# A change to a kernel

A Trainium2 kernel in raw Bass. Each change is traced through the code before it is run; then its result is given, and at the end why.

## The inputs

From the reference program:

~~~python
kernel_name = 'mk_seq_preln_d1_jaxref_r8_15c86d'
~~~

The reference program's inputs, by name, type and shape:

~~~text
L0_attn_x: float32 [32, 256, 128]
L0_attn_W_hg: float32 [384, 128]
L0_attn_b_hg: float32 [384]
L0_attn_W_out: float32 [128, 192]
L0_attn_b_out: float32 [128]
L0_attn_h0: float32 [192]
L0_ffn_ln1_g: float32 [128]
L0_ffn_ln1_b: float32 [128]
L0_ffn_ln2_g: float32 [128]
L0_ffn_ln2_b: float32 [128]
L0_ffn_Wq: float32 [128, 128]
L0_ffn_Wk: float32 [128, 128]
L0_ffn_Wv: float32 [128, 128]
L0_ffn_Wo: float32 [128, 128]
L0_ffn_Wg: float32 [128, 8]
L0_ffn_W1: float32 [8, 128, 512]
L0_ffn_b1: float32 [8, 512]
L0_ffn_W2: float32 [8, 512, 128]
L0_ffn_b2: float32 [8, 128]
~~~

## The kernel

This version passes the check below. Parts that the changes do not touch are left out, as marked.

~~~python
from contextlib import ExitStack
import numpy as np
import concourse.bass as bass
from concourse import mybir
ALU = mybir.AluOpType
ACT = mybir.ActivationFunctionType
AX = mybir.AxisListType
F32 = mybir.dt.float32
F16 = mybir.dt.float16
I32 = mybir.dt.int32
U32 = mybir.dt.uint32
P = 128
D = 128
NB, SL = 32, 256
T = NB * SL
NT = T // P
NG = NT // 4
NO = NT // 8
DI = 192
HC = DI // 2
HK = 64
NCH = DI // HK
H, DH = 16, 8
NE, F = 8, 512
FC = F // P
BS = 256
SEQ0 = [0, 12, 24, NB]
NP = len(SEQ0) - 1
TILE0 = [q * SL // P for q in SEQ0]
GRP0 = [q // 2 for q in SEQ0]
OCT0 = [q // 4 for q in SEQ0]
BLK0 = [0] + [2 * q * SL // BS + NE - 1 for q in SEQ0[1:-1]]
BLK0.append(BLK0[-1] + 2 * (NB - SEQ0[-2]) * SL // BS + NE - 1)
NBLK = BLK0[-1]
HN = TILE0[1]
TAB0 = [0, 2 * SEQ0[1] * SL // BS - (NE - 1)] + BLK0[2:]
NTAB = max(t1 - t0 for t0, t1 in zip(TAB0, TAB0[1:]))
NCLEAR = -(-NBLK * BS // 512)
EPS = 1e-5
MUL = 32.0
BIG = 3.0e38
C_ID = 0
C_TRI = C_ID + P
C_KEY = C_TRI + P
C_END = C_KEY + NE
def constants():
    c = np.zeros((P, C_END), np.float32)
    c[:, C_ID:C_ID + P] = np.eye(P)
    c[:, C_TRI:C_TRI + P] = np.triu(np.ones((P, P)), 1)
    c[:, C_KEY:C_KEY + NE] = NE - np.arange(NE)
    blocks = np.arange(NBLK, dtype=np.float32)[None]
    edge = np.zeros((4, 4, 2, SL), np.float16)
    edge[:, :, 1, :] = MUL
    return c, edge.reshape(4, -1), blocks
def layer_kernel(nc, x, w_hg, b_hg, w_out, b_out, h0, g1, be1, g2, be2, wq, wk, wv, wo, wg, w1, b1,
                 w2, b2, const, const_sel, const_blk, out):
    x_tok = x.rearrange("b (m p) d -> p (b m) d", p=P)
    out_tok = out.rearrange("b (m p) d -> p (b m) d", p=P)
    xs = nc.dram_tensor("expert_in", (NBLK * BS, 2 * D), F16, kind="Internal").ap()
    ys = nc.dram_tensor("expert_out", (NBLK * BS, D), F32, kind="Internal").ap()
    hl_dram = nc.dram_tensor("qk_parts", (NB, P, 4, SL), F16, kind="Internal").ap()
    ctx = ExitStack()
    with ctx:
        def sb(name, shape, dt=F32):
            return ctx.enter_context(nc.sbuf_tensor(name, shape, dt))
        def sem(name):
            return ctx.enter_context(nc.semaphore(name))
        bank = [ctx.enter_context(nc.psum_tensor(f"bank{k}", [P, 512], F32)) for k in range(8)]
        cst = sb("cst", [P, C_END])
        ident = cst[:, C_ID:C_ID + P]
        blkn = sb("blkn", [1, NBLK])
        ones = sb("ones", [P, P])
        X = sb("X", [P, NT, D])
        HT = sb("HT", [P, T])
        HTS = HT[:, :].bitcast(F16).rearrange("p (c t) -> p c t", c=2)
        MH = HT[:, :].rearrange("p (n d) -> p n d", d=D)
        V32 = MH
        MHL = HT[:, :].bitcast(F16).rearrange("p (n d) -> p n d", d=2 * D)
        Z = sb("Z", [P, NT, D])
        zflat = Z[:, :, :].rearrange("p n d -> p (n d)")
        mom = sb("mom", [P, 8, 6])
        ssum, sdif, sm2, sq = (sb(n, [P, 8]) for n in ("ssum", "sdif", "sm2", "sq"))
        mean = [sb(f"mean{s}", [P, 8]) for s in range(2)]
        vv, rr, nmr = ([sb(f"{n}{s}", [P, 2, 8]) for s in range(2)] for n in ("vv", "rr", "nmr"))
        mhalf = sb("mhalf", [P, 2, 8])
        xh = [sb(f"xh{s}", [P, 8, D]) for s in range(2)]
        bhg = sb("bhg", [P, 2, NCH])
        bh2 = sb("bh2", [P, 2, NCH])
        h0s = sb("h0s", [P, NCH])
        h0g = sb("h0g", [P, NCH])
        ones16 = sb("ones16", [P, P], F16)
        bqkv = sb("bqkv", [P, 3])
        id16 = sb("id16", [P, P], F16)
        aff = sb("aff", [P, 4])
        wos = sb("wos", [P, D])
        wgs = sb("wgs", [P, NE])
        b1s = sb("b1s", [P, NE * FC])
        b2b = sb("b2b", [P, NE, D])
        wst = [sb(f"wst{s}", [P, F]) for s in range(2)]
        w1h, w1l = (sb(n, [P, NE, F], F16) for n in ("w1h", "w1l"))
        w2p = sb("w2p", [P, NE, FC, 2, D], F16)
        QK = [sb(f"QK{s}", [P, 4, 2, SL], F16) for s in range(4)]
        VA = [sb(f"VA{s}", [P, 16, 64]) for s in range(2)]
        arena = sb("arena", [P, 8640])
        at = [0]
        def view(n, dt=F32):
            words = n if dt == F32 else n // 2
            v = arena[:, at[0]:at[0] + words]
            at[0] += words
            assert at[0] <= 8640
            return v if dt == F32 else v.bitcast(dt)
        at[0] = 6976
        whg = view(2 * 2 * DI, F16).rearrange("p (a c) -> p a c", a=2)
        wout = view(NCH * D).rearrange("p (a d) -> p a d", a=NCH)
        bo16 = view(2 * D, F16).rearrange("p (a d) -> p a d", a=2)
        w3 = view(3 * D).rearrange("p (a d) -> p a d", a=3)
        w3h, w3l = (view(3 * D, F16).rearrange("p (a d) -> p a d", a=3) for _ in range(2))
        at[0] = 0
        def gate_view(k, s):
            return zflat[:, (3 * k + s) * 512:(3 * k + s + 1) * 512]
        zg, ag, sh, gv = ([gate_view(k, s) for s in range(3)] for k in range(4))
        whg_in = zflat[:, 6144:6144 + 2 * DI]
        w3_in = zflat[:, 6528:6528 + 3 * D].rearrange("p (a d) -> p a d", a=3)
        bo32 = zflat[:, 6912:6912 + D]
        bo_hi = zflat[:, 7040:7040 + D // 2].bitcast(F16)
        ot = [view(NCH * 512).rearrange("p (c t) -> p c t", c=NCH) for _ in range(2)]
        zero = view(512)
        at[0] = 0
        hl = [view(2 * 4 * SL, F16).rearrange("p (b c t) -> p b c t", b=2, c=4) for _ in range(2)]
        htg = [view(2 * 512, F16).rearrange("p (c t) -> p c t", c=2) for _ in range(2)]
        at[0] = 0
        PT = [view(512) for _ in range(8)]
        CT = view(512).rearrange("p (a t) -> p a t", a=2)
        nmax = [view(2 * H).rearrange("p (t h) -> p t h", t=2) for _ in range(2)]
        nmt = [view(SL, F16)[0:H, :] for _ in range(2)]
        rden = view(2 * H).rearrange("p (t h) -> p t h", t=2)
        CN = view(2 * D).rearrange("p (t d) -> p t d", t=2)
        CNT = view(SL)
        at[0] = 0
        MT_last = [view(512) for _ in range(2)]
        at[0] = 5472
        MT = view(512)
        lgs = [view((t1 - t0) * NE) for t0, t1 in zip(TILE0, TILE0[1:])]
        key, oh1, oh2, l2, cum = (view(HN * NE) for _ in range(5))
        by_token = [view(HN) for _ in range(9)]
        w_2, dif = by_token[5:7]
        tot, off, over, endl, shift, room, free, full = (view(NE) for _ in range(8))
        cnts, begs, nblk, rows = (view(2 * NE) for _ in range(4))
        endb = view(3 * NE)
        at[0] = 5472 + 512 + NT * NE
        blkc = view(3 * NE * (TAB0[2] - TAB0[1]))[0:1, :]
        assert 3 * NE * (TAB0[2] - TAB0[1]) <= 5 * HN * NE
        blkf = sb("blkf", [1, NTAB])
        blki = sb("blki", [1, NTAB], I32)
        blke = sb("blke", [1, NBLK], I32)
        cntn = sb("cntn", [P, 2 * NE], I32)
        idx = sb("idx", [P, 2, NT], U32)
        wts = sb("wts", [P, 2, NT])
        XT = [wst[q // 2][:, BS * (q % 2):BS * (q % 2) + BS].bitcast(F16).rearrange("p (c t) -> p c t", c=2)
              for q in range(4)]
        at[0] = 1024
        G32 = [view(FC * BS) for _ in range(2)]
        GH, GL = ([QK[s][:, 2 * k:2 * k + 2, :, :].rearrange("p a b t -> p (a b t)") for s in range(4)]
                  for k in range(2))
        YB = [view(2 * D).rearrange("p (h d) -> p h d", h=2) for _ in range(2)]
        at[0] = 0
        gat = [Z, MH]
        ob = [view(4 * D).rearrange("p (n d) -> p n d", n=4) for _ in range(2)]
        cmb = view(4 * D).rearrange("p (n d) -> p n d", n=4)
        const_in = sem("const_in")
        hg_in = sem("hg_in")
        qkv_in = sem("qkv_in")
        bout_in = sem("bout_in")
        params_in = sem("params_in")
        more_in = sem("more_in")
        y_own = sem("y_own")
        x_in = [sem(f"x_in{k}") for k in range(NO)]
        dve_own = sem("dve_own")
        pool_own = sem("pool_own")
        zero_ready = sem("zero_ready")
        rows_clear = sem("rows_clear")
        ones_ready = sem("ones_ready")
        preset = sem("preset")
        bout_ready = sem("bout_ready")
        whg_ready = sem("whg_ready")
        bias_ready = sem("bias_ready")
        w3_perm = sem("w3_perm")
        w3_ready = sem("w3_ready")
        b3_done = sem("b3_done")
        b3_ready = sem("b3_ready")
        h0_sig = sem("h0_sig")
        norm1 = sem("norm1")
        rs1 = sem("rs1")
        nmr1 = sem("nmr1")
        xh1a = sem("xh1a")
        xh1p = sem("xh1p")
        tp1 = sem("tp1")
        xt_hi = sem("xt_hi")
        xt_lo = sem("xt_lo")
        hg_done = sem("hg_done")
        sig_h = sem("sig_h")
        sig_g = sem("sig_g")
        g_ready = sem("g_ready")
        v_ready = sem("v_ready")
        scan_done = sem("scan_done")
        y_done = sem("y_done")
        x1_ready = sem("x1_ready")
        norm3 = sem("norm3")
        rs3 = sem("rs3")
        nmr3 = sem("nmr3")
        xh3 = sem("xh3")
        z_act = sem("z_act")
        z_pool = sem("z_pool")
        tp3 = sem("tp3")
        ht_hi = sem("ht_hi")
        ht_lo = sem("ht_lo")
        edge_in = sem("edge_in")
        qk_zero = sem("qk_zero")
        qkv_done = sem("qkv_done")
        hi_ready = sem("hi_ready")
        lo_ready = sem("lo_ready")
        v3_ready = sem("v3_ready")
        hl_out = [sem(f"hl_out{k}") for k in range(2)]
        qk_in = [sem(f"qk_in{k}") for k in range(4)]
        va_ready = sem("va_ready")
        s_done = sem("s_done")
        max_done = sem("max_done")
        nmt_done = sem("nmt_done")
        nmt_ready = sem("nmt_ready")
        nmt_in = [sem(f"nmt_in{k}") for k in range(4)]
        st_done = sem("st_done")
        exp_done = sem("exp_done")
        pv_done = sem("pv_done")
        ct_ready = sem("ct_ready")
        ctt_done = sem("ctt_done")
        cn_ready = sem("cn_ready")
        cnt_done = sem("cnt_done")
        cnt_ready = sem("cnt_ready")
        wo_done = sem("wo_done")
        x3_ready = sem("x3_ready")
        wst_in = [sem(f"wst_in{k}") for k in range(2)]
        wsplit = sem("wsplit")
        norm5 = sem("norm5")
        rs5 = sem("rs5")
        nmr5 = sem("nmr5")
        st5 = sem("st5")
        ln5_own = sem("ln5_own")
        xh5 = sem("xh5")
        norm_last = sem("norm_last")
        rs_last = sem("rs_last")
        lg_read = sem("lg_read")
        cnt_read = sem("cnt_read")
        xh5a = sem("xh5a")
        xh5d = sem("xh5d")
        tp5 = sem("tp5")
        mt_ready = sem("mt_ready")
        mh_ready = sem("mh_ready")
        base_ready = sem("base_ready")
        lg_done = sem("lg_done")
        tot_ready = sem("tot_ready")
        cnt_sum = sem("cnt_sum")
        dif_ready = sem("dif_ready")
        exp6 = sem("exp6")
        idx_ready = sem("idx_ready")
        tab_ready = sem("tab_ready")
        route_done = sem("route_done")
        scattered = [sem(f"scattered{k}") for k in range(NP)]
        xt_in = [sem(f"xt_in{k}") for k in range(4)]
        x7_ready = sem("x7_ready")
        hi5_ready = sem("hi5_ready")
        b1_done = sem("b1_done")
        b1_added = sem("b1_added")
        w1_own = sem("w1_own")
        id_ready = sem("id_ready")
        up_done = sem("up_done")
        gelu_done = sem("gelu_done")
        gl_ready = sem("gl_ready")
        down_done = sem("down_done")
        yb_ready = sem("yb_ready")
        yb_out = [sem(f"yb_out{k}") for k in range(2)]
        gat_in = [sem(f"gat_in{k}") for k in range(1 + NG - GRP0[1])]
        comb = sem("comb")
        o_out = [sem(f"o_out{k}") for k in range(2)]
        den_ready = sem("den_ready")
        gh_own = sem("gh_own")
        gh_act = sem("gh_act")
        cmb_own = sem("cmb_own")
        NPAR = 24
        ROUTE = [q + 4 for q in SEQ0[1:]]
        ROUTE0 = ROUTE[0]
        LAST = NO - 1
        def stats_at(b):
            return (b - 5) // 4 if b >= 5 and (b - 5) % 4 == 0 and (b - 5) // 4 < LAST else None
        def group_at(b):
            j, g = divmod(b, 4)
            return 2 * j + g if b >= 0 and g < 2 and j < LAST else None
        LEAD = 26
        def flat(ap):
            return ap.rearrange("p a d -> p (a d)")
        def tiles(buf, i):
            return buf[:, 4 * i:4 * i + 4, :]
        def octet(buf, j):
            return buf[:, 8 * j:8 * j + 8, :]
        def used(eng, sem_, n):
            if not isinstance(n, int) or n >= 1:
                eng.wait_ge(sem_, n)
        def part_of(tile):
            return sum(tile >= t for t in TILE0[1:-1])
        def blocks(eng, first, body, next_part=None, begin=1):
            begin = TAB0[1] // 4 - 1 if next_part else begin
            for b in range(first, 4 * begin):
                if next_part and b == TAB0[1] - 7:
                    next_part(1)
                body(b, b % 4)
            end = NBLK // 4 - 2
            cuts = [(TAB0[2] - 7) // 4] if next_part else []
            for p, (r0, r1) in enumerate(zip([begin] + cuts, cuts + [end])):
                if p:
                    next_part(2)
                with eng.Fori(r0, r1) as r:
                    for q in range(4):
                        body(4 * r + q, q)
            for b in range(4 * end, NBLK):
                body(b, b % 4)
        def exists(b):
            return not isinstance(b, int) or 0 <= b < NBLK
        block = ctx.enter_context(nc.Block())
        @block.sync
        def _(sp):
            def load_x(j):
                sp.dma_start(octet(X, j), x_tok[:, 8 * j:8 * j + 8, :]).then_inc(x_in[j], 16)
            def par(dst, src):
                sp.dma_start(dst, src, allow_slow_non_contiguous=True).then_inc(params_in, 16)
            def per_channel(h, col, src):
                for c, lo, hi, u, at_ in ((0, 0, 64, 0, 0), (1, 64, 96, 0, 0), (1, 0, 32, 1, 32), (2, 32, 96, 1, 0)):
                    par(col[64 * h + at_:64 * h + at_ + hi - lo, :, c:c + 1], src[lo:hi, u::2])
            def more(dst, src):
                sp.dma_start(dst, src).then_inc(more_in, 16)
            load_x(0)
            sp.dma_start(cst[:, :], const).then_inc(const_in, 16)
            load_x(1)
            sp.dma_start(whg_in, w_hg).then_inc(hg_in, 16)
            load_x(2)
            load_x(3)
            for k, src in enumerate((wq, wk, wv)):
                sp.dma_start(w3_in[:, k, :], src).then_inc(qkv_in, 16)
            load_x(4)
            load_x(5)
            sp.wait_ge(preset, 2)
            for r in range(4):
                sp.dma_start(bo32[32 * r:32 * r + 1, :], b_out).then_inc(bout_in, 16)
            load_x(6)
            load_x(7)
            for h in range(2):
                par(wout[64 * h:64 * h + 64, :, :], w_out.rearrange("(c r) d -> r c d", r=HK))
                per_channel(h, bhg, b_hg)
                per_channel(h, h0s[:, :].rearrange("p (a c) -> p a c", a=1), h0)
            for k, src in enumerate((g1, be1, g2, be2)):
                par(aff[:, k:k + 1], src)
            par(wos[:, :], wo)
            par(wgs[:, :], wg)
            more(blkn[:, :], const_blk)
            more(b1s[:, :], b1)
            more(b2b[:, :, :], b2.rearrange("(a e) d -> a e d", a=1).broadcast_to([P, NE, D]))
            sp.wait_ge(x_in[NO - 1], 16)
            sp.wait_ge(zero_ready, 1)
            rows = NBLK * BS // P
            xz = xs.rearrange("(p r) d -> p (r d)", r=rows)
            for k in range(NCLEAR):
                w = min(1024, rows * 2 * D - 1024 * k)
                sp.dma_start(xz[:, 1024 * k:1024 * k + w], zero.bitcast(F16)[:, 0:w]).then_inc(rows_clear, 16)
            sp.wait_ge(qk_zero, 4)
            for s in range(4):
                sp.dma_start(QK[s][31::32, :, :, :].rearrange("j g c t -> j (g c t)"), const_sel).then_inc(edge_in, 16)
            def load_qk(n):
                k = n // 2
                sp.wait_ge(hl_out[k % 2], 16 * (k // 2 + 1))
                if n >= 4:
                    sp.wait_ge(st_done, 16 * (n - 4) + 16)
                else:
                    sp.wait_ge(edge_in, 64)
                for r, (q, k) in enumerate(((0, 2), (1, 2), (0, 3))):
                    sp.dma_start(QK[n % 4][r::4, :, :, :], hl_dram[n, :, q:k + 1:k - q, :]
                                 .rearrange("(m g) c t -> m g c t", g=4)).then_inc(qk_in[n % 4], 16)
            for i in range(NG):
                sp.wait_ge(hi_ready, i + 1)
                sp.wait_ge(lo_ready, i + 1)
                sp.dma_start(hl_dram[2 * i:2 * i + 2].rearrange("b p c t -> p b (c t)"),
                             hl[i % 2].rearrange("p b c t -> p b (c t)")).then_inc(hl_out[i % 2], 16)
                if 3 <= i < 6:
                    load_qk(i - 3)
            def load_max(n):
                sp.wait_ge(nmt_ready, n + 1)
                sp.dma_start(QK[n % 4][31::32, :, 0, :], nmt[n % 2])\
                  .then_inc(nmt_in[n % 4], 16)
            def load_weight(k):
                if k >= 2:
                    sp.wait_ge(wsplit, 2 * (k - 1))
                e = k % NE
                if k < NE:
                    sp.dma_start(wst[k % 2][:, :], w1[e]).then_inc(wst_in[k % 2], 16)
                else:
                    sp.dma_start(wst[k % 2][:, :].rearrange("p (c f) -> p c f", c=FC),
                                 w2[e].rearrange("(c f) d -> f c d", f=P)).then_inc(wst_in[k % 2], 16)
            load_max(0)
            for n in range(1, NB):
                if n + 2 < NB:
                    load_qk(n + 2)
                load_max(n)
                if n < 2 * NE:
                    load_weight(n - 1)
                if n == 2 * NE - 1:
                    load_weight(n)
            def store_block(b, s):
                sp.wait_ge(yb_ready, b + 1)
                sp.dma_start(ys[bass.ds(b * BS, BS), :].rearrange("(h p) d -> p h d", p=P), YB[s])\
                  .then_inc(yb_out[s], 16)
            def load_block(b, q):
                sp.dma_start_transpose(XT[q], xs[bass.ds(b * BS, BS), :]).then_inc(xt_in[q], 16)
            def blocks_io(b, q):
                if exists(b + 7):
                    sp.wait_ge(up_done, b + 4)
                    load_block(b + 7, (q + 3) % 4)
                store_block(b, q % 2)
# ... lines 425 to 437 left out
        def _(pool):
            nc.gpsimd.memset(mhalf[:, :, :], -0.5).then_inc(preset, 1)
            def power(j, ready, done, n):
                pool.wait_ge(ready, j + 1)
                nc.gpsimd.tensor_tensor(rr[j % 2][:, 0:n, :], vv[j % 2][:, 0:n, :], mhalf[:, 0:n, :], ALU.pow)\
                    .then_inc(done, 1)
            def scaled(dst, src, j, n, t):
                return nc.gpsimd.tensor_scalar(dst, src, rr[j % 2][:, n, t:t + 1], nmr[j % 2][:, n, t:t + 1],
                                               ALU.mult, ALU.add)
            def power1(j):
                if j >= 2:
                    pool.wait_ge(xh1a, j - 1)
                    pool.wait_ge(xh1p, j - 1)
                power(j, norm1, rs1, 1)
            def normed1(j):
                pool.wait_ge(nmr1, j + 1)
                if j >= 2:
                    pool.wait_ge(tp1, j - 1)
                for t in range(4, 8):
                    last = scaled(xh[j % 2][:, t, :], X[:, 8 * j + t, :], j, 0, t)
                last.then_inc(xh1p, 1)
# ... lines 459 to 465 left out
            for s in range(2):
                nc.gpsimd.memset(QK[s][:, :, :, :].rearrange("p g c t -> p (g c t)"), 0.0).then_inc(qk_zero, 1)
            pool.wait_ge(pool_own, 2)
            for s in range(2):
# ... lines 470 to 511 left out
            def power3(j):
                if j >= 2:
                    pool.wait_ge(z_act, 2 * j - 2)
                    pool.wait_ge(z_pool, 2 * j - 2)
                power(j, norm3, rs3, 2)
            def normed3(i):
                j = i // 2
                pool.wait_ge(nmr3, j + 1)
                if i >= 4:
                    pool.wait_ge(tp3, i - 3)
                for t in range(4):
                    k = 4 * (i % 2) + t
                    last = scaled(xh[j % 2][:, k, :], X[:, 4 * i + t, :], j, 1, k)
                last.then_inc(xh3, 1)
            def zed(i):
                j, k = i // 2, 4 * (i % 2) + 3
                scaled(Z[:, 4 * i + 3, :], X[:, 4 * i + 3, :], j, 0, k).then_inc(z_pool, 1)
# ... lines 529 to 569 left out
            def small5(op, *args):
                op(*args).then_inc(ln5_own, 1)
            def moments5(j):
                T_, S_ = nc.gpsimd.tensor_tensor, nc.gpsimd.tensor_scalar
# ... lines 574 to 599 left out
            def hi5(j):
                pool.wait_ge(va_ready, 2 * (4 * j + 4))
                pool.wait_ge(xh5, 2 * j + 2)
                nc.gpsimd.tensor_copy(octet(MHL, j)[:, :, 0:D], xh[j % 2][:, :, :]).then_inc(hi5_ready, 1)
            def lo5(j):
                pool.wait_ge(hi5_ready, j + 1)
                nc.gpsimd.tensor_tensor(octet(MHL, j)[:, :, D:2 * D], xh[j % 2][:, :, :], octet(MHL, j)[:, :, 0:D],
                                        ALU.subtract).then_inc(mh_ready, 1)
            def base(j):
                nc.gpsimd.tensor_tensor(octet(X, j), octet(X, j), octet(Z, j), ALU.add).then_inc(base_ready, 1)
            def scatter(n, k):
                pool.indirect_dma_start(xs, bass.IndirectOffsetOnAxis(idx[:, k, n:n + 1], 0),
                                        MHL[:, n, :], None).then_inc(scattered[part_of(n)], 16)
            def scatter_step(i):
                return 16 * (ROUTE0 + 4) + i * 12 // 5
# ... lines 615 to 675 left out
        def _(act):
            def copy(dst, src):
                return nc.scalar.activation(dst, src, ACT.Copy)
            def normed1(j):
                act.wait_ge(nmr1, j + 1)
                if j >= 2:
                    act.wait_ge(tp1, j - 1)
                for t in range(4):
                    last = nc.scalar.activation(xh[j % 2][:, t, :], X[:, 8 * j + t, :], ACT.Identity,
                                                bias=nmr[j % 2][:, 0, t:t + 1], scale=rr[j % 2][:, 0, t:t + 1])
                last.then_inc(xh1a, 1)
            def hi1(j):
                act.wait_ge(tp1, j + 1)
                for h in range(2):
                    last = copy(HTS[:, 0, 1024 * j + 512 * h:1024 * j + 512 * h + 512], bank[4 + 2 * (j % 2) + h][:, :])
                last.then_inc(xt_hi, 1)
            act.wait_ge(zero_ready, 1)
            for s in range(2, 4):
                qk = QK[s][:, :, :, :].rearrange("p g c t -> p (g c t)")
                for k in range(4):
                    last = copy(qk[:, 512 * k:512 * k + 512], zero)
# ... lines 697 to 706 left out
            def gates(u):
                s, c, k = u % 3, u % NCH, u % 2
                H_, G_ = bank[2 * k][:, :], bank[2 * k + 1][:, :]
# ... lines 710 to 718 left out
            def zed(i):
                j = i // 2
                act.wait_ge(nmr3, j + 1)
                for t in range(3):
                    k = 4 * (i % 2) + t
                    last = nc.scalar.activation(Z[:, 4 * i + t, :], X[:, 4 * i + t, :], ACT.Identity,
                                                bias=nmr[j % 2][:, 0, k:k + 1], scale=rr[j % 2][:, 0, k:k + 1])
                last.then_inc(z_act, 1)
            def hi3(i):
                act.wait_ge(tp3, i + 1)
                if i >= 2:
                    act.wait_ge(qkv_done, i - 1)
                copy(htg[i % 2][:, 0, :], bank[6 + i % 2][:, :]).then_inc(ht_hi, 1)
# ... lines 732 to 750 left out
            def exp_step(t):
                act.wait_ge(st_done, t + 1)
                if t >= 8:
                    act.wait_ge(pv_done, t // 4 - 1)
                nc.scalar.activation(PT[t % 8], bank[3 + t % 2][:, :], ACT.Exp, scale=DH ** -0.5)\
                    .then_inc(exp_done, 1)
            def max_evac(n):
                act.wait_ge(nmt_done, n + 1)
                if n >= 2:
                    act.wait_ge(nmt_in[(n - 2) % 4], 16 * ((n - 2) // 4 + 1))
                nc.scalar.activation(nmt[n % 2], bank[7][0:H, 0:SL], ACT.Copy, scale=1.0 / MUL)\
                    .then_inc(nmt_ready, 1)
            def ctx_evac(b):
                act.wait_ge(pv_done, 4 * b + 4)
                if b:
                    act.wait_ge(ctt_done, b)
                copy(CT, bank[5][:, :].rearrange("p (a t) -> p a t", a=2)).then_inc(ct_ready, 1)
            def cnt_evac(b):
                act.wait_ge(cnt_done, b + 1)
                nc.scalar.activation(CNT, bank[6][:, 0:SL], ACT.Identity, bias=bqkv[:, 2:3]).then_inc(cnt_ready, 1)
            def mt_evac(k):
                act.wait_ge(tp5, k + 1)
                if k:
                    act.wait_ge(lg_done, k)
                nc.scalar.activation(MT, bank[6][:, :], ACT.Identity, bias=aff[:, 3:4], scale=aff[:, 2:3])\
                    .then_inc(mt_ready, 1)
            def exp_gate(part):
                act.wait_ge(dif_ready, part + 1)
                n = TILE0[part + 1] - TILE0[part]
                nc.scalar.activation(w_2[:, 0:n], dif[:, 0:n], ACT.Exp).then_inc(exp6, 1)
# ... lines 781 to 812 left out
            def experts(b, q):
                if exists(b + 2):
                    gelu(b + 2, (q + 2) % 4)
            def normed_last():
                act.wait_ge(nmr5, 1)
                act.wait_ge(tp5, 2 * LAST - 2)
                act.wait_ge(mh_ready, LAST - 1)
                for t in range(4):
                    last = nc.scalar.activation(xh[LAST % 2][:, t, :], Z[:, 8 * LAST + t, :], ACT.Identity,
                                                bias=nmr[1][:, 0, t:t + 1], scale=rr[1][:, 0, t:t + 1])
                last.then_inc(xh5a, 1)
            def mt_last():
                for g in range(2):
                    act.wait_ge(tp5, 2 * LAST + g + 1)
                    nc.scalar.activation(MT_last[g], bank[g][:, :], ACT.Identity, bias=aff[:, 3:4],
                                         scale=aff[:, 2:3]).then_inc(mt_ready, 1)
            def hi_last():
                act.wait_ge(xh5a, 1)
                act.wait_ge(xh5d, 1)
                copy(octet(MHL, LAST)[:, :, 0:D], xh[LAST % 2][:, :, :]).then_inc(hi5_ready, 1)
# ... lines 833 to 842 left out
        def _(dve):
            V = nc.vector
            count = [0]
            def own(ins):
                ins.then_inc(dve_own, 1)
                count[0] += 1
            def settled():
                dve.wait_ge(dve_own, count[0])
            def stats(j, buf):
                for t in range(8):
                    last = V.bn_stats(mom[:, t, :], buf[:, 8 * j + t, :])
                own(last)
                settled()
# ... lines 856 to 869 left out
            def offsets(j, rs, done, n=1):
                s = j % 2
                dve.wait_ge(rs, j + 1)
                for r in range(n):
                    last = V.scalar_tensor_tensor(nmr[s][:, r, :], mean[s][:, :], -1.0, rr[s][:, r, :],
                                                  ALU.mult, ALU.mult)
                last.then_inc(done, 1)
            def moments1(j):
                dve.wait_ge(x_in[j], 16)
                stats(j, X)
                moments(j, norm1)
            def lo1(j):
                dve.wait_ge(xt_hi, j + 1)
                for h in range(2):
                    t = slice(1024 * j + 512 * h, 1024 * j + 512 * h + 512)
                    last = V.scalar_tensor_tensor(HTS[:, 1, t], HTS[:, 0, t], -1.0, bank[4 + 2 * (j % 2) + h][:, :],
                                                  ALU.mult, ALU.add)
                last.then_inc(xt_lo, 1)
# ... lines 888 to 905 left out
            def values(u):
                s, c = u % 3, u % NCH
                dve.wait_ge(sig_h, u + 1)
                V.scalar_tensor_tensor(gv[s], bank[2 * (u % 2)][:, :], bh2[:, 0, c:c + 1], sh[s], ALU.add, ALU.max)\
                    .then_inc(g_ready, 1)
            def product(u):
                s = u % 3
                dve.wait_ge(g_ready, u + 1)
                dve.wait_ge(sig_g, u + 1)
                V.tensor_tensor(zg[s], zg[s], gv[s], ALU.mult).then_inc(v_ready, 1)
            def scans(u):
                s, c, j = u % 3, u % NCH, u // NCH
                dve.wait_ge(v_ready, u + 1)
                if c == 0 and j >= 2:
                    dve.wait_ge(y_done, j - 1)
                for b in range(2):
                    t = slice(SL * b, SL * b + SL)
                    V.tensor_tensor_scan(ot[j % 2][:, c, t], ag[s][:, t], zg[s][:, t], h0g[:, c:c + 1],
                                         ALU.mult, ALU.add).then_inc(scan_done, 1)
            def add_y(j):
                dve.wait_ge(y_done, j + 1)
                for h in range(2):
                    x = tiles(X, 2 * j + h)
                    V.tensor_tensor(x, bank[6 - 2 * (j % 2) + h][:, :].rearrange("p (n d) -> p n d", d=D),
                                    x, ALU.add).then_inc(x1_ready, 1)
            def moments3(j):
                dve.wait_ge(x1_ready, 2 * j + 2)
                stats(j, X)
                moments(j, norm3, True)
# ... lines 935 to 949 left out
            def lo3(i):
                dve.wait_ge(ht_hi, i + 1)
                V.scalar_tensor_tensor(htg[i % 2][:, 1, :], htg[i % 2][:, 0, :], -1.0, bank[6 + i % 2][:, :],
                                       ALU.mult, ALU.add).then_inc(ht_lo, 1)
            def parts3(i):
                s = i % 2
                dve.wait_ge(hi_ready, i + 1)
                for c in range(2):
                    last = V.scalar_tensor_tensor(hl[s][:, :, 2 * c + 1, :],
                                                  bank[3 * s + c][:, :].rearrange("p (b t) -> p b t", b=2),
                                                  bqkv[:, c:c + 1], hl[s][:, :, 2 * c, :], ALU.add, ALU.subtract)
                last.then_inc(lo_ready, 1)
# ... lines 962 to 977 left out
            def max_chunk(u):
                n, g, j = u // 16, u // 4 % 4, u % 4
                dve.wait_ge(s_done, u + 1)
                if u % 16 == 0 and n >= 2:
                    dve.wait_ge(nmt_done, n - 1)
                V.tensor_reduce(nmax[n % 2][:, :, 4 * j + g],
                                bank[u % 3][:, :].rearrange("p (q t) -> p q t", q=2),
                                AX.X, ALU.max, negate=True).then_inc(max_done, 1)
            def b1_add(k):
                dve.wait_ge(b1_done, k + 1)
                dve.wait_ge(more_in, 48)
                V.tensor_tensor(b1s[:, FC * k:FC * k + FC], b1s[:, FC * k:FC * k + FC],
                                bank[7][:, 256 + FC * k:256 + FC * k + FC], ALU.add).then_inc(b1_added, 1)
# ... lines 991 to 999 left out
            def ctx_add(b):
                dve.wait_ge(wo_done, b + 1)
                z2 = Z[:, 2 * b:2 * b + 2, :]
                V.tensor_tensor(z2, bank[7][:, 0:2 * D].rearrange("p (n d) -> p n d", d=D), z2, ALU.add)\
                    .then_inc(x3_ready, 1)
            def stat5(j, t):
                if t == 0:
                    dve.wait_ge(x3_ready, 4 * j + 4)
                    if j:
                        dve.wait_ge(norm5, j)
                last = V.bn_stats(mom[:, t, :], Z[:, 8 * j + t, :])
                if t == 7:
                    last.then_inc(st5, 1)
            def read_logits(k):
                dve.wait_ge(lg_done, k + 1)
                part = part_of(4 * k)
                g = k - GRP0[part]
                V.tensor_copy(lgs[part][:, 4 * NE * g:4 * NE * g + 4 * NE], bank[7][:, 288:288 + 4 * NE])\
                    .then_inc(lg_read, 1)
            def step(ins):
                own(ins)
                settled()
            def by_tile(v):
                return v.rearrange("p (n e) -> p n e", e=NE)
            def by_expert(v):
                return v.rearrange("p (e n) -> p e n", e=NE)
# ... lines 1026 to 1034 left out
                def over_e(v):
                    return v[:, :, None].broadcast_to([P, nt, NE])
# ... lines 1037 to 1164 left out
            routes = [route(part) for part in range(NP - 1)]
            for u in range(LEAD):
                max_chunk(u)
            for b in range(NB + 1):
                for c in range(16):
                    if 16 * b + c + LEAD < 16 * NB:
                        max_chunk(16 * b + c + LEAD)
                    if stats_at(b) is not None and c < 8:
                        stat5(stats_at(b), c)
# ... lines 1174 to 1179 left out
                    for r0, rest in zip(ROUTE, routes):
                        if 16 * r0 + 6 <= 16 * b + c < 16 * r0 + 22 or 16 * r0 + 37 <= 16 * b + c < 16 * r0 + 78:
                            next(rest, None)
                            if 16 * b + c + LEAD >= 16 * NB:
                                next(rest, None)
                    if b == NB and c < 6:
# ... lines 1186 to 1196 left out
            def split(b, q):
                dve.wait_ge(gelu_done, b + 1)
                used(dve, down_done, b - 3)
                V.tensor_copy(GH[q][:, 2 * BS:], G32[q % 2][:, 2 * BS:]).then_inc(gh_own, 1)
                dve.wait_ge(gh_act, b + 1)
                dve.wait_ge(gh_own, b + 1)
                V.tensor_tensor(GL[q], G32[q % 2], GH[q], ALU.subtract).then_inc(gl_ready, 1)
# ... lines 1204 to 1212 left out
            def experts(b, q):
                if exists(b - 1):
                    y_out(b - 1, (q + 1) % 2)
                if exists(b + 2):
                    split(b + 2, (q + 2) % 4)
# ... lines 1218 to 1228 left out
            def logits_last():
                dve.wait_ge(lg_done, 2 * NO)
                step(V.tensor_copy(lgs[NP - 1][:, -8 * NE:], bank[0][:, 0:8 * NE]))
                dve.wait_ge(lg_read, 2 * LAST)
# ... lines 1233 to 1272 left out
        def _(pe):
            def mm(dst, lhsT, rhs, start=True, stop=True):
                return nc.tensor.matmul(dst, lhsT, rhs, start=start, stop=stop)
            def transposes(bk, src, t0):
                for t in range(4):
                    last = nc.tensor.transpose(bk[:, P * t:P * t + P], src[:, t0 + t, :], ident)
                return last
# ... lines 1280 to 1282 left out
                if j >= 2:
                    pe.wait_ge(xt_lo, j - 1)
                transposes(bank[4 + 2 * (j % 2)], xh[j % 2], 0)
                pe.wait_ge(xh1p, j + 1)
                transposes(bank[5 + 2 * (j % 2)], xh[j % 2], 4).then_inc(tp1, 1)
            pe.wait_ge(w3_perm, 5)
            pe.wait_ge(params_in, 16 * NPAR)
            for c in range(3):
                last = mm(bank[3][:, c:c + 1], w3[:, c, :], aff[:, 1:2])
            last.then_inc(b3_done, 1)
            pe.wait_ge(whg_ready, 2)
            pe.wait_ge(bout_ready, 4)
            pe.wait_ge(preset, 4)
            def hidden_gate(u, k):
                s, c, j = u % 2, u % NCH, u // NCH
                if c == 0 and k == 0:
                    pe.wait_ge(xt_lo, j + 1)
                if u == 1 and k == 0:
                    pe.wait_ge(b3_ready, 1)
                if u >= 2 and k == 0:
                    pe.wait_ge(sig_g, u - 1)
                    pe.wait_ge(g_ready, u - 1)
                w = slice(DI * k + HK * c, DI * k + HK * c + HK)
                for n, (wp, xp) in enumerate(((0, 0), (0, 1), (1, 0))):
                    for h in range(2):
                        last = mm(bank[2 * s + k][HK * h:HK * h + HK, :], whg[:, wp, w],
                                  HTS[:, xp, 1024 * j + 512 * h:1024 * j + 512 * h + 512],
                                  start=n == 0, stop=n == 2)
                last.then_inc(hg_done, 1)
            def y_piece(j, t):
                if t == 0:
                    if j >= 2:
                        pe.wait_ge(x1_ready, 2 * j - 2)
                    pe.wait_ge(scan_done, 2 * NCH * (j + 1))
                d = slice(P * t, P * t + P)
                for c in range(-1, NCH):
                    for h in range(2):
                        r = slice(HK * h, HK * h + HK)
                        dst = bank[6 - 2 * (j % 2) + h][:, d]
                        if c < 0:
                            last = mm(dst, ones16[r, :], bo16[r, 0, :], stop=False)
                        else:
                            last = mm(dst, ot[j % 2][r, c, d], wout[r, c, :], start=False, stop=c == NCH - 1)
                if t == 3:
                    last.then_inc(y_done, 1)
            for u in range(NCH * NO):
                for k in range(2):
                    hidden_gate(u, k)
                    if u > NCH and u % NCH:
                        y_piece(u // NCH - 1, 2 * (u % NCH) - 2 + k)
            for t in range(4):
                y_piece(NO - 1, t)
            def tp3_step(i):
                pe.wait_ge(xh3, i + 1)
                if i >= 2:
                    pe.wait_ge(ht_lo, i - 1)
                transposes(bank[6 + i % 2], xh[i // 2 % 2], 4 * (i % 2)).then_inc(tp3, 1)
            def qkv(i):
                s = i % 2
                pe.wait_ge(ht_lo, i + 1)
                if i >= 2:
                    pe.wait_ge(lo_ready, i - 1)
                    pe.wait_ge(v3_ready, i - 1)
                pairs = ((w3h, 0), (w3h, 1), (w3l, 0))
                for c in range(2):
                    for n, (w, xp) in enumerate(pairs):
                        mm(bank[3 * s + c][:, :], w[:, c, :], htg[s][:, xp, :], start=n == 0, stop=n == 2)
                for t in range(4):
                    for n, (w, xp) in enumerate(pairs):
                        last = mm(bank[3 * s + 2][:, P * t:P * t + P], htg[s][:, xp, P * t:P * t + P], w[:, 2, :],
                                  start=n == 0, stop=n == 2)
                last.then_inc(qkv_done, 1)
            pe.wait_ge(w3_ready, 2)
            pe.wait_ge(x1_ready, NG - 2)
            pe.wait_ge(scan_done, 2 * NCH * NO)
            for i in range(NG + 1):
                if i < NG:
                    tp3_step(i)
                if i == 2:
                    pe.wait_ge(x1_ready, NG)
                if i >= 1:
                    qkv(i - 1)
            def st_half(t, kt):
                n, g, j = t // 16, t // 4 % 4, t % 4
                k = QK[n % 4][32 * j:32 * j + 32, g, :, :]
                return mm(bank[3 + t % 2][:, SL * kt:SL * kt + SL], k[:, 1, P * kt:P * kt + P], k[:, 0, :])
            def s_half(u, qt):
                n, g, j = u // 16, u // 4 % 4, u % 4
                k = QK[n % 4][32 * j:32 * j + 31, g, :, :]
                return mm(bank[u % 3][:, SL * qt:SL * qt + SL], k[:, 0, P * qt:P * qt + P], k[:, 1, :])
            def st_waits(t):
                if t % 16 == 0:
                    n = t // 16
                    pe.wait_ge(nmt_in[n % 4], 16 * (n // 4 + 1))
                if t >= 2:
                    pe.wait_ge(exp_done, t - 1)
            def s_waits(u):
                if u % 16 == 0:
                    n = u // 16
                    pe.wait_ge(qk_in[n % 4], 48 * (n // 4 + 1))
                if u >= 3:
                    pe.wait_ge(max_done, u - 2)
            def scores(t, u, st, sc):
                if st:
                    st_waits(t)
                if sc:
                    s_waits(u)
                for half in range(2):
                    if st:
                        a = st_half(t, half)
                    if sc:
                        b = s_half(u, half)
                if st:
                    a.then_inc(st_done, 1)
                if sc:
                    b.then_inc(s_done, 1)
            def warm(t):
                u = t + LEAD
                pe.wait_ge(max_done, min(u - 2, 16 * NB))
                k = QK[(NB - 1) % 4][0:31, 0, :, :]
                for qt in range(2):
                    mm(bank[u % 3][:, SL * qt:SL * qt + SL], k[:, 0, P * qt:P * qt + P], k[:, 1, :])
            def pv(G):
                b, g = G // 4, G % 4
                gp, gg = g // 2, g % 2
                pe.wait_ge(exp_done, 4 * G + 4)
                if g == 0:
                    pe.wait_ge(va_ready, 2 * b + 2)
                    if b:
                        pe.wait_ge(ct_ready, b)
                for kt in range(2):
                    for j in range(4):
                        c = 64 * (8 * kt + 4 * gp + j) + 32 * gg
                        last = mm(bank[5][32 * j:32 * j + 32, SL * gp:SL * gp + SL],
                                  VA[b % 2][:, 8 * kt + 4 * gp + j, 32 * gg:32 * gg + 32],
                                  PT[(4 * G + j) % 8][:, SL * kt:SL * kt + SL],
                                  start=gg == 0 and kt == 0, stop=gg == 1 and kt == 1)
                last.then_inc(pv_done, 1)
            def max_t(n):
                pe.wait_ge(max_done, 16 * n + 16)
                if n > 0:
                    pe.wait_ge(nmt_ready, n)
                    pe.wait_ge(x3_ready, max(n - 2, 0))
                for qt in range(2):
                    last = mm(bank[7][0:H, P * qt:P * qt + P], nmax[n % 2][:, qt, :], ident)
                last.then_inc(nmt_done, 1)
            def b1_shift(k, half):
                if half == 0:
                    pe.wait_ge(wst_in[k % 2], 16 * (k // 2 + 1))
                    pe.wait_ge(x3_ready, k + 1)
                for c in range(FC // 2 * half, FC // 2 * half + FC // 2):
                    last = mm(bank[7][:, 256 + FC * k + c:256 + FC * k + c + 1], wst[k % 2][:, P * c:P * c + P],
                              aff[:, 3:4])
                if half == 1:
                    last.then_inc(b1_done, 1)
            def ctx_t(b):
                pe.wait_ge(ct_ready, b + 1)
                if b:
                    pe.wait_ge(cnt_ready, b)
                for qt in range(2):
                    for gp in range(2):
                        last = nc.tensor.transpose(bank[6][:, SL * qt + P * gp:SL * qt + P * gp + P],
                                                   CT[:, gp, P * qt:P * qt + P], ident)
                last.then_inc(ctt_done, 1)
            def ctx_n(b):
                pe.wait_ge(cn_ready, b + 1)
                for qt in range(2):
                    last = nc.tensor.transpose(bank[6][:, P * qt:P * qt + P], CN[:, qt, :], ident)
                last.then_inc(cnt_done, 1)
            def ctx_o(b, more):
                pe.wait_ge(cnt_ready, b + 1)
                if more:
                    pe.wait_ge(nmt_ready, b + 3)
                for qt in range(2):
                    last = mm(bank[7][:, P * qt:P * qt + P], CNT[:, P * qt:P * qt + P], wos[:, :])
                last.then_inc(wo_done, 1)
            def tp5_group(k):
                j, g = divmod(k, 2)
                pe.wait_ge(xh5, k + 1)
                transposes(bank[6], xh[j % 2], 4 * g).then_inc(tp5, 1)
            def logits(k, dst, mt, tiles=range(4)):
                if tiles[0] == 0:
                    pe.wait_ge(mt_ready, k + 1)
                for t in tiles:
                    last = mm(dst[:, NE * t:NE * t + NE], mt[:, P * t:P * t + P], wgs[:, :])
                if tiles[-1] == 3:
                    last.then_inc(lg_done, 1)
            def counts(part, dst):
                pe.wait_ge(tot_ready, part + 1)
                mm(dst[:, 0:NE], ones[:, 0:P], tot)
                mm(dst[:, NE:2 * NE], cst[:, C_TRI:C_TRI + P], tot).then_inc(cnt_sum, 1)
            pe.wait_ge(lo_ready, NG - 1)
            pe.wait_ge(v3_ready, NG - 1)
            for u in range(LEAD):
                scores(0, u, False, True)
                if u == 17:
                    max_t(0)
            pe.wait_ge(lo_ready, NG)
            pe.wait_ge(v3_ready, NG)
            def expert_of(b):
                return pe.value_load(blke[0:1, bass.ds(b, 1)], min_val=0, max_val=NE - 1)
            def up_part(w, e, c):
                return w[:, bass.ds(e, 1), P * c:P * c + P].rearrange("p a f -> p (a f)")
            def up(b, q, e):
                for c in range(FC):
                    dst = bank[2 + 2 * (q % 2) + c // 2][:, BS * (c % 2):BS * (c % 2) + BS]
                    mm(dst, up_part(w1h, e, c), XT[q][:, 0, :], stop=False)
                    yield
                    mm(dst, up_part(w1h, e, c), XT[q][:, 1, :], start=False, stop=False)
                    yield
                    last = mm(dst, up_part(w1l, e, c), XT[q][:, 0, :], start=False)
                    if c < FC - 1:
                        yield
                last.then_inc(up_done, 1)
                yield
            def down(b, q, e):
                for h in range(2):
                    dst = bank[6 + q % 2][:, 2 * P * h:2 * P * h + 2 * P]
                    for c in range(FC):
                        x = slice(BS * c + P * h, BS * c + P * h + P)
                        w = w2p[:, bass.ds(e, 1), c, :, :].rearrange("p a k d -> p (a k d)")
                        mm(dst, GH[q][:, x], w, start=c == 0, stop=False)
                        yield
                        w = w2p[:, bass.ds(e, 1), c, 0, :].rearrange("p a d -> p (a d)")
                        last = mm(dst[:, 0:P], GL[q][:, x], w, start=False, stop=c == FC - 1)
                        if h == 0 or c < FC - 1:
                            yield
                last.then_inc(down_done, 1)
                yield
            known = {}
            def experts(b):
                q, u, qu = b % 4, b + 3, (b + 3) % 4
                for x in (u, b):
                    if exists(x) and x not in known:
                        known[x] = expert_of(x)
                ups, downs = [], []
                if exists(u):
                    pe.wait_ge(xt_in[qu], 4 * (u - qu) + 16)
                    used(pe, gelu_done, u - 1)
                    ups = up(u, qu, known[u])
                if exists(b):
                    pe.wait_ge(gl_ready, b + 1)
                    used(pe, yb_ready, b - 1)
                    downs = down(b, q, known.pop(b))
                for turn in range(12):
                    for _ in zip(range(1), ups):
                        pass
                    for _ in zip(range(1 + turn % 2), downs):
                        pass
                    if turn == 4 and exists(b + 4):
                        if b + 4 in TAB0:
                            pe.wait_ge(tab_ready, TAB0.index(b + 4) + 1)
                        known[b + 4] = expert_of(b + 4)
            for t in range(16 * NB + 16):
                b, c = t // 16, t % 16
                if b < NB:
                    scores(t, t + LEAD, True, t + LEAD < 16 * NB)
                if 16 * NB - LEAD <= t < 16 * NB:
                    warm(t)
                if c % 4 == 2 and 6 <= t < 16 * NB + 6:
                    pv((t - 6) // 4)
                if c < 2 and 2 <= b < 2 + NE:
                    b1_shift(b - 2, c)
                if c in (3, 4) and group_at(b - 7) is not None:
                    pe.wait_ge(x3_ready, b - 1)
                    pe.wait_ge(lg_read, group_at(b - 7))
                    logits(group_at(b - 7), bank[7][:, 288:288 + 4 * NE], MT, range(2 * c - 6, 2 * c - 4))
                for part in range(NP - 1):
                    if c == 3 and b == ROUTE[part] + 2:
                        pe.wait_ge(x3_ready, b - 1)
                        counts(part, bank[7][:, 320:320 + 2 * NE])
                if b > 0 and c == 5:
                    if group_at(b - 7) is not None:
                        pe.wait_ge(mt_ready, group_at(b - 7) + 1)
                    ctx_t(b - 1)
                if b + 1 < NB and c == 8:
                    if 2 <= b < 2 + NE:
                        pe.wait_ge(b1_added, b - 1)
                    if group_at(b - 7) is not None:
                        pe.wait_ge(lg_read, group_at(b - 7) + 1)
                    if b - 2 in ROUTE:
                        pe.wait_ge(cnt_read, ROUTE.index(b - 2) + 1)
                    max_t(b + 1)
                if b > 0 and c == 9:
                    ctx_n(b - 1)
                if b > 0 and c == 12:
                    ctx_o(b - 1, b + 1 < NB)
                if c == 13 and group_at(b - 6) is not None:
                    tp5_group(group_at(b - 6))
                if b == NB and c == 6:
                    pe.wait_ge(tab_ready, 1)
                    pe.wait_ge(max_done, 16 * NB)
                    pe.wait_ge(wsplit, 4 * NE)
                    experts(-3)
                if b == NB and c == 10:
                    experts(-2)
            pe.wait_ge(x3_ready, NB)
            experts(-1)
            experts(0)
            pe.wait_ge(xh5a, 1)
            transposes(bank[0], xh[LAST % 2], 0).then_inc(tp5, 1)
            pe.wait_ge(xh5d, 1)
            transposes(bank[1], xh[LAST % 2], 4).then_inc(tp5, 1)
            experts(1)
            pe.wait_ge(mt_ready, 2 * NO)
            for g in range(2):
                logits(2 * LAST + g, bank[0][:, 4 * NE * g:4 * NE * g + 4 * NE], MT_last[g])
            for b in range(2, NBLK):
                if b == 7:
                    counts(NP - 1, bank[1][:, 0:2 * NE])
                experts(b)
def kernel(**inputs):
    import concourse.bacc as bacc
    from concourse.bass_utils import run_bass_kernel_spmd
    a = {k: np.asarray(v) for k, v in inputs.items()}
    const, const_sel, const_blk = constants()
    arrays = {
        "x": a["L0_attn_x"],
        "w_hg": a["L0_attn_W_hg"].T,
        "b_hg": a["L0_attn_b_hg"].reshape(4, HC).T,
        "w_out": a["L0_attn_W_out"].T,
        "b_out": a["L0_attn_b_out"].reshape(1, D),
        "h0": a["L0_attn_h0"].reshape(2, HC).T,
        "g1": a["L0_ffn_ln1_g"].reshape(D, 1),
        "be1": a["L0_ffn_ln1_b"].reshape(D, 1),
        "g2": a["L0_ffn_ln2_g"].reshape(D, 1),
        "be2": a["L0_ffn_ln2_b"].reshape(D, 1),
        "wq": a["L0_ffn_Wq"],
        "wk": a["L0_ffn_Wk"],
        "wv": a["L0_ffn_Wv"],
        "wo": a["L0_ffn_Wo"],
        "wg": a["L0_ffn_Wg"],
        "w1": a["L0_ffn_W1"],
        "b1": a["L0_ffn_b1"].reshape(NE, FC, P).transpose(2, 0, 1).reshape(P, NE * FC),
        "w2": a["L0_ffn_W2"],
        "b2": a["L0_ffn_b2"],
        "const": const,
        "const_sel": const_sel,
        "const_blk": const_blk,
    }
    arrays = {k: np.ascontiguousarray(v) for k, v in arrays.items()}
    nc = bacc.Bacc("TRN2", target_bir_lowering=False, num_devices=1)
    args = [nc.dram_tensor(k, v.shape, mybir.dt.from_np(v.dtype), kind="ExternalInput").ap()
            for k, v in arrays.items()]
    args.append(nc.dram_tensor("out", (NB, SL, D), F32, kind="ExternalOutput").ap())
    layer_kernel(nc, *args)
    return run_bass_kernel_spmd(nc, [arrays], core_ids=[0]).results[0]["out"]
~~~

## The check

Each version is built for the chip and then run in the instruction-level simulator with its race detector on. The run must end, and the outputs must be finite and agree with the reference within bounds. A version can fail by a data race, a semaphore race, a deadlock, NaN or inf, wrong values, a read of memory that it has not written, or a refusal by the build. The simulator fills memory that was never written with NaN and refuses most reads of bytes that still belong to an earlier tile. The race detector takes semaphore waits and drains, with what follows from them, as order. Queue order serves between TensorE's matmuls and transposes, except in the row-tile case below; on another engine it does not order a compute instruction's write after an earlier compute instruction's read, whatever the distance. It also counts as data races, when nothing orders them, two engines on one PSUM bank and 32-partition quadrant, reads included; two matmuls from different row tiles of one tiling mode into one bank and quadrant; and two Pool instructions in which different Q7 cores both read or both write the same 16 partitions, the cores being counted from each operand's start partition. A wait on an engine's compute instruction covers its earlier compute instructions. Most reads of SBUF or PSUM bytes last written under another tensor's name are refused, padding included.

## Change 1, to the kernel above

~~~diff
--- before.py
+++ after.py
@@ -226,6 +226,7 @@
         s_done = sem("s_done")
         max_done = sem("max_done")
         nmt_done = sem("nmt_done")
+        unread_done = sem("unread_done")
         nmt_ready = sem("nmt_ready")
         nmt_in = [sem(f"nmt_in{k}") for k in range(4)]
         st_done = sem("st_done")
@@ -1475,6 +1476,11 @@
             pe.wait_ge(v3_ready, NG - 1)
             for u in range(LEAD):
                 scores(0, u, False, True)
+                k = QK[u // 16 % 4][96:127, u // 4 % 4, :, :]
+                for qt in range(2):
+                    last = mm(bank[3][:, SL * qt:SL * qt + SL], k[:, 0, P * qt:P * qt + P], k[:, 1, :])
+                if u == LEAD - 1:
+                    last.then_inc(unread_done, 1)
                 if u == 17:
                     max_t(0)
             pe.wait_ge(lo_ready, NG)
@@ -1533,6 +1539,7 @@
                         if b + 4 in TAB0:
                             pe.wait_ge(tab_ready, TAB0.index(b + 4) + 1)
                         known[b + 4] = expert_of(b + 4)
+            pe.wait_ge(unread_done, 1)
             for t in range(16 * NB + 16):
                 b, c = t // 16, t % 16
                 if b < NB:
~~~

### Trace

1. The diff, in order.
   - Hunk 1 adds the semaphore `unread_done`.
   - Hunk 2, in the PE prologue over `u in range(LEAD)`, adds two matmuls per trip. They read `QK[u // 16 % 4][96:127, u // 4 % 4, :, :]` and write `bank[3][:, 0:256]` and `[:, 256:512]`. At u=25 the last one increments `unread_done`.
   - Hunk 3 adds `pe.wait_ge(unread_done, 1)` before the main loop.

2. Semaphore. `unread_done` has one increment, at u=LEAD-1=25, and one waiter, PE itself, later in program order. The increment rides on a matmul that was issued before the wait, so value 1 is always reached. There is no hang here and no second increment that could meet the wait.

3. Operands. `k[:, 0, P*qt:P*qt+P]` is fp16 [31, 128], stationary. `k[:, 1, :]` is fp16 [31, 256], moving. The output is 128 partitions by 256 fp32, which is 1 KiB of one 2 KiB bank. The start partition is 96, so the row tile is 3, as in `s_half` with j=3. These operands are legal.

4. Are QK partitions 96..126 written first? For u=0..15 the slot is 0 and for u=16..25 it is 1. `scores(0, u, False, True)` runs before the added lines and calls `s_waits(u)`: u=0 waits `qk_in[0]` >= 48 and u=16 waits `qk_in[1]` >= 48. All three loads of the slot have then landed. The rows at r=3 come from the memset that SP awaits through `qk_zero`. `load_max` writes only `31::32`, so row 127, which is outside 96:127. Slot 0 is reloaded by `load_qk(4)` after `st_done` 16, later than these reads in TensorE order. The reads are covered.

5. Row tiles. `s_half` writes `bank[u % 3]`, banks 0 to 2, with row tile u%4. The added pair writes bank 3 always with row tile 3. Within the prologue no two row tiles share a bank. `st_half(0, ...)` later writes bank 3 with row tile 0, and the `unread_done` wait stands before it. That place closes.

6. Who owned bank 3 before? `qkv(i)` has `s = i % 2` and writes `bank[3 * s + c]`. NT=64 and NG=16, so the last call is `qkv(15)`: s=1, banks 3, 4 and 5. Bank 3 holds the c=0 projection of group 15. `qkv(14)` used banks 0, 1 and 2.

7. Who reads bank 3 of group 15? `parts3(15)` on VectorE does `dve.wait_ge(hi_ready, 16)` and reads `bank[3 * s + c][:, :]`, which for c=0 is bank 3. It then increments `lo_ready` to 16. The ScalarE step that raises `hi_ready` is in left-out lines; the VectorE read alone is enough for this question.

8. Is that read ordered before the added write at u=0? The prologue follows `pe.wait_ge(lo_ready, NG - 1)` and `pe.wait_ge(v3_ready, NG - 1)`, both 15. These cover groups 0 to 14, which frees banks 0 to 2 for `s_half`. The waits for 16 stand after the prologue loop.
   - `s_waits(0)` waits `qk_in[0]` >= 48, raised by `load_qk(0)`. SP issues it at i=3 of its loop, which concerns groups up to 3 only.
   - For u<3 there is no `max_done` wait.
   - At u=3, `max_done` >= 1 comes from `max_chunk(0)`. Whether that orders group 15's read for later trips does not matter to trips 0, 1 and 2.

   So at u=0 PE issues a `start=True` matmul into bank 3 with nothing between it and `parts3(15)`.

9. Consequence. The write at u=0 covers all 128 partitions and all 512 columns of bank 3 over two matmuls, exactly the bytes VectorE is still to read for group 15. The Trainium skill's PSUM page says two engines on one bank and quadrant at once collide, and that the hardware does not arbitrate. The race detector sees an unordered TensorE write and VectorE read. If the write wins, q of sequences 30 and 31 is replaced too, giving wrong values, but the unordered pair is itself the fault.

10. Remaining place: the main loop. `st_waits(0)` relies on the `lo_ready` 16 wait that follows the prologue, which is unchanged. The added writes at u=25 precede `st_half(0)` in queue order with a completed wait. No further fault is found.

11. Weighing. Semaphore, operands, initialisation and row tiles all close. The bank 3 write at u=0..2 against `parts3(15)` is unordered on every schedule, because no wait on PE carries group 15's evacuation before the loop ends. The forecast is a data race on PSUM bank 3; wrong values would only follow from it.

Verdict before the run: it fails with a data race (chance of passing: 3 in 100).

### Result

The version failed with a data race.

~~~text
PsumBankConflict: PSUM bank conflict (core 0): Activation READ(bank3) and the earlier PE WRITE(bank3) both use PSUM bank 3, partitions 0-31, and nothing orders them: the earlier instruction is PE instruction #975 and engine Activation is only synchronized with PE instructions through #963.
Prior Instruction I-10466 :  PE Matmult out=[dt.float32@bank3_set+256:[[512, 128], [1, 256]]] in=[dt.float16@QK0_set+196864:[[2048, 31], [1, 256]], dt.float16@QK0_set+196736:[[2048, 31], [1, 128]]] start_tensor_calc=True stop_tensor_calc=True tile_size=(32, 128) tile_position=(96, 0) 
Current Instruction I-2717 : ACT Activation wait:S[hl_out1]>=112 out=[dt.float16@arena_set+2048:[[17280, 128], [1024, 2], [1, 256]]] in=[dt.float32@bank3_set:[[512, 128], [1, 512]], dt.float32@bqkv_set:[[3, 128], [1, 1]], 1, 0] func=ActivationFunctionType.Identity 
~~~

## Trying a fix

Step 8 found this unordered bank 3 write; the message names group 15's earlier ScalarE reader, waiting `hl_out1` >= 112, against PE #975, with order only through #963. A repair needs a drained bank: bank 6 qualifies, because `qkv(15)` waits `ht_lo` >= 16.

~~~diff
--- before.py
+++ after.py
@@ -1479,5 +1479,5 @@
                 k = QK[u // 16 % 4][96:127, u // 4 % 4, :, :]
                 for qt in range(2):
-                    last = mm(bank[3][:, SL * qt:SL * qt + SL], k[:, 0, P * qt:P * qt + P], k[:, 1, :])
+                    last = mm(bank[6][:, SL * qt:SL * qt + SL], k[:, 0, P * qt:P * qt + P], k[:, 1, :])
                 if u == LEAD - 1:
                     last.then_inc(unread_done, 1)
~~~

`ht_lo` >= 16 covers `lo3(14)`, which itself waited for `hi3(14)`, so both readers of bank 6 are finished. Its next printed user is `ctx_t(0)`, after the `unread_done` wait. All added writes use row tile 3, and `max_t(0)` stays in bank 7. The remaining risk is a left-out use of bank 6 or a second fault that the first one hid; both look unlikely. Chance of passing: 94 in 100.

The patched version passed the check.

The run confirms, in the simulator and not on a chip, that bank 6 removes the conflict and that no second fault was hidden. The patch cures the fault: operands, the number of matmuls, the semaphore and the prologue's overlap with group 15 all stay, and only the target bank changes. A drained bank is not the only repair: waiting for `lo_ready` at `NG` before the loop would also order bank 3, but would give up that overlap.

## Why change 1 failed

The rule, from the check and the Trainium skill's PSUM page: two engines on one bank and quadrant need an order. Before the change the prologue wrote only banks 0 to 2 and 7, and bank 3 was next written after the waits for `NG`. A chip could be harmed as well: that page gives no arbitration and wrong data for colliding readers, and `start=True` replaces the projection.

The trace in hindsight. Steps 6 to 8 decided it. The trace paired the write with VectorE's `parts3(15)`, while the check reported ScalarE's read of the same group and bank, which step 7 set aside as left out. The cause is the same.

Step 11's "no wait on PE carries group 15's evacuation before the loop ends" is unsupported: at u=3, `pe.wait_ge(max_done, u - 2)` waits for 1, and whether that covers `parts3(15)` depends on VectorE calls in left-out lines. Trips 0 to 2 stay unprotected either way.

Step 5's "Within the prologue no two row tiles share a bank" is false: `s_half` writes `bank[u % 3]` with row tile `u % 4`, so u=0 (row tile 0) and u=3 (row tile 3) both write bank 0. The `max_done` wait in `s_waits` keeps them apart. The added pair itself keeps to one row tile in its bank.

Recounted and right: NG=16, `qkv(14)` in banks 0 to 2, `qk_in` 48, sequences 30 and 31. The patched version keeps the operands and the semaphore, so its pass settles steps 2 to 4 for the simulator.

To carry over. When matmuls are added to a prologue that runs ahead of the previous phase's last evacuation, check which group the waits before it cover and which PSUM banks the uncovered group still occupies.
